# A change to a kernel

A Trainium2 kernel in raw Bass. Each change is traced through the code before it is run; then its result is given, and at the end why.

## The inputs

From the reference program:

~~~python
kernel_name = 'mk_gnn_ffn_d2_gnn_r8_33c9d3'
~~~

The reference program's inputs, by name, type and shape:

~~~text
x: float32 [6250, 256]
src: int32 [106250]
dst: int32 [106250]
L0_gnn_W1: float32 [256, 256]
L0_gnn_b1: float32 [256]
L0_gnn_W2: float32 [256, 256]
L0_gnn_b2: float32 [256]
L0_gnn_prelu_a: float32 []
L0_ffn_W_ih: float32 [1024, 256]
L0_ffn_W_hh: float32 [1024, 256]
L0_ffn_b_ih: float32 [1024]
L0_ffn_b_hh: float32 [1024]
L0_ffn_W_lin: float32 [2, 256]
L0_ffn_b_lin: float32 [2]
L0_ffn_fw_att: float32 [1, 256]
L0_ffn_bw_att: float32 [1, 256]
L1_gnn_W: float32 [8, 256, 32]
L1_gnn_a: float32 [8, 64]
L1_ffn_router_w1: float32 [256, 128]
L1_ffn_router_b1: float32 [128]
L1_ffn_router_w2: float32 [128, 6]
L1_ffn_router_b2: float32 [6]
L1_ffn_expert_w1: float32 [6, 256, 256]
L1_ffn_expert_b1: float32 [6, 256]
L1_ffn_expert_w2: float32 [6, 256, 256]
L1_ffn_expert_b2: float32 [6, 256]
L1_ffn_expert_w3: float32 [6, 256, 256]
L1_ffn_expert_b3: float32 [6, 256]
~~~

## The kernel

This version passes the check below. Parts that the changes do not touch are left out, as marked.

~~~python
from contextlib import ExitStack
import concourse.bass as bass
from concourse import mybir
F32 = mybir.dt.float32
I32 = mybir.dt.int32
BF16 = mybir.dt.bfloat16
F32R = mybir.dt.float32r
ALU = mybir.AluOpType
ACT = mybir.ActivationFunctionType
AX = mybir.AxisListType
P = 128
N = 6250
D = 256
NB = 49
NP_ = NB * P
BG = 7
NG = NB // BG
BC = BG * P
E = 106250
TIT = 16
JT = 8
NIT = 52
NT = NIT * TIT
NJ = NT // JT
EP = NT * P
H8 = 8
C = 125
L = 50
BIG = 1.0e30
SETTLED = 4.0e-6
NEXP = 6
HC = BC // 2
T2 = 256
RW = D + 2
REG = 6400
STEPS = 56
NX = 4
XR = NEXP * REG + 512
W1, W2, W3 = 0, 2 * D, 4 * D + 4
B1, B2, B3 = 4 * D, 4 * D + 2, 6 * D + 4
WT = B3 + D
DW = 24
G0 = 50
GS = NJ - G0
FIRST_G = 24
FIRST_D = 17
QS, QT, REACH = 4, 104, 64
QW = REACH + QT + REACH
ND = 5
RELEASED = (5, 11, 17)
ZEROED = (8, 14, 20, 24)
# ... lines 52 to 58 stand in the diff
    def __init__(self, nc, ctx):
        self.nc, self.ctx = nc, ctx
    def sb(self, name, shape, dt=F32):
        return self.ctx.enter_context(self.nc.sbuf_tensor(name, shape, dt))
    def ps(self, name, shape, dt=F32):
        return self.ctx.enter_context(self.nc.psum_tensor(name, shape, dt))
    def sem(self, name):
        Mem.semaphores.append(self.nc.alloc_semaphore(name=name))
        return Mem.semaphores[-1]
def renew_semaphores(nc):
    nc.clear_and_free_semaphores(Mem.semaphores)
    nc.all_engine_barrier()
    Mem.semaphores = []
def blocks_of(t):
    return t.rearrange("(g b p) c -> g p b c", b=BG, p=P)
def in_sevens(t):
    return t[0:NP_, :].rearrange("(g p b) c -> g p b c", b=BG, p=P)
def stage_opening(nc, cst, io, normed, others, flat):
    with ExitStack() as ctx:
        m = Mem(nc, ctx)
        ii = m.sb("c_iota_i", [P, P], I32)
        dst_f = m.sb("c_dst_f", [P, NT])
        dst_i = m.sb("c_dst_i", [P, NT], I32)
        span = m.sb("c_span", [1, NJ + 1])
        own_i, own_p = m.sb("c_own_i", [P, 1], I32), cst["own_p"]
        first_f, apart = m.sb("c_first_f", [P, NJ]), m.sb("c_apart", [P, NJ])
        early, many = m.sb("c_early", [1, NJ + 9]), m.sb("c_many", [1, 1])
        long_run, longest = m.sb("c_long_run", [P, QS, QT]), m.sb("c_longest", [P, 1])
        halos = flat[:, 2 * (NP_ + P):2 * (NP_ + P) + 2 * QS * QW].bitcast(I32)
        near = halos[:, QS * QW:2 * QS * QW].rearrange("p (q c) -> p q c", q=QS)
        is_wide, fixed = m.sb("c_is_wide", [1, 2]), m.sb("c_fixed", [1, NJ])
        ps = m.ps("c_ps", [P, 3, 512])
        xs = [flat[:, g * BG * D:(g + 1) * BG * D].rearrange("p (b c) -> p b c", c=D) for g in range(NG)]
        st, mv = m.sb("c_st", [P, 2, BG, 6]), m.sb("c_mv", [P, 2, BG, 2])
        var, std, rstd = (m.sb(f"c_{n}", [P, 2, BG]) for n in ("var", "std", "rstd"))
        x_in = [m.sem(f"c_x_in{g}") for g in range(NG)]
        counted, averaged, inverted = m.sem("c_counted"), m.sem("c_averaged"), m.sem("c_inverted")
        root_in, root_out = m.sem("c_root_in"), m.sem("c_root_out")
        normal, stored, aside = m.sem("c_normal"), m.sem("c_stored"), m.sem("c_aside")
        loaded, iota_ok, zeroed, ident_ok = m.sem("c_loaded"), m.sem("c_iota"), m.sem("c_zeroed"), m.sem("c_ident")
        v, bc, run_v = m.sem("c_v"), m.sem("c_bc"), m.sem("c_run_v")
        haloed, run_out, met = m.sem("c_haloed"), m.sem("c_run_out"), m.sem("c_met")
        block = ctx.enter_context(nc.Block())
        half = NT // 2
        heads = dst_f[0:1, :].rearrange("p (g k) -> p g k", k=JT)[:, :, 0:1].rearrange("p g k -> p (g k)")
        @block.sync
        def _(sp):
            sp.dma_start(dst_i[:], io["dstT"]).then_inc(loaded, 16)
            for n, halo in enumerate((io["src_halo"], io["dst_halo"])):
                sp.dma_start(halos[:, n * QS * QW:(n + 1) * QS * QW], halo).then_inc(haloed, 16)
            for to, view in others:
                sp.dma_start(to, view).then_inc(aside, 16)
            for g in range(NG):
# ... lines 112 to 125 left out
        def _(pool):
# ... lines 127 to 132 left out
            pool.memset(cst["before"][:], 1.0).then_inc(zeroed, 1)
            pool.wait_ge(zeroed, 2)
            pool.affine_select(out=cst["before"][:], in_=cst["before"][:], compare_op=ALU.is_gt, fill=0.0,
                               base=0, pattern=[[1, P]], channel_multiplier=-1).then_inc(ident_ok, 1)
        @block.vector
        def _(dve):
# ... lines 139 to 174 left out
            for h in range(2):
                dve.tensor_tensor(cst["rel"][:, 0, h * half:(h + 1) * half], dst_f[:, h * half:(h + 1) * half],
                                  ps[:, h, 0:half], ALU.subtract).then_inc(v, 1)
# ... lines 178 to 237 left out
        def _(pe):
            pe.wait_ge(v, 5)
            for h in range(2):
                pe.matmul(ps[:, h, 0:half], cst["ones"][0:1, :], dst_f[0:1, h * half:(h + 1) * half], start=True,
# ... lines 242 to 245 left out
def narrow_or_wide(cst, eng, program):
    for flag, joint in ((0, JT), (1, 1)):
        other_case = eng.value_load(cst["wide"][0:1, flag:flag + 1], min_val=0, max_val=1)
        with eng.If(other_case < 1):
# ... lines 250 to 266 left out
        self.flat, self.at = flat, 0
# ... lines 268 to 273 left out
        self.at = at
def stage_row_pass(nc, cst, name, kind, table, to, both, acc, acc_counts, degrees=None, w_from=None, bias_from=None, own=None,
                   builds=False, xt_d=None):
    R, OG, LA, LAG = 3, 3, 2, 3
# ... lines 278 to 291 left out
    with ExitStack() as ctx:
        m = Mem(nc, ctx)
        room = Room(acc[:].rearrange("p k n -> p (k n)"))
        rows = room.take(R * JT * W).rearrange("p (r t c) -> p r t c", r=R, t=JT)
# ... lines 296 to 299 left out
        NX, NY = 2 if builds else 3 if makes else 4, 2 if builds else 4
# ... lines 301 to 304 left out
        part = [m.ps(f"{name}_part{b}", [P, 512]) for b in range(4)]
        fixed = m.ps(f"{name}_fixed", [P, 512])
        iota = fixed[:, 0:P]
        low, high = both[:, :, 0:D], both[:, :, D:2 * D]
        if bias_from is not None:
            bias_row, bias = room.take(D), fixed[:, P:P + D]
        if turns:
            psT = [m.ps(f"{name}_psT{b}", [P, 512]) for b in range(2)]
        parked = []
        if makes:
            w = room.take(2 * D)
            parked.append((w, part[1][:]))
            w = w.rearrange("p (k n) -> p k n", k=2)
            turned_x = [room.take(2 * P).rearrange("p (k n) -> p k n", k=2) for _ in range(2)]
            psY = m.ps(f"{name}_psY", [P, 512])
            y = [room.take(D) for _ in range(NY)]
        if kind != "edge":
            bent_low = room.take(D)
        if kind == "mid":
            fill = room.take(NT // 2)
            by_block = room.take(P)[0:NB, :]
            deg, total, upto, none = (room.take(NB) for _ in range(4))
        if kind == "last":
            at_node = [room.take(2 * D) for _ in range(3)]
            parked += [(at_node[0], part[1][:]), (at_node[1], psT[0][:])]
            at_node = [t.rearrange("p (c n) -> p c n", c=2) for t in at_node]
            row = [room.take(D) for _ in range(2)]
            xt = [room.take(2 * P).rearrange("p (k n) -> p k n", k=2) for _ in range(2)]
            st, mv = room.take(6), [room.take(2) for _ in range(2)]
            var, std = ([room.take(1) for _ in range(2)] for _ in range(2))
            rstd = room.take(1)
        if builds:
            place = m.sb(f"{name}_place", [P, QS, QT], I32)
            room.skip_to(2 * (NP_ + P))
            spent = acc_flat[:, room.at:room.at + 4 * QS * QW + 2 * QS * QT]
            src_i, dst_i, key, apart = (room.take(QS * QW).bitcast(I32).rearrange("p (q c) -> p q c", q=QS)
                                        for _ in range(4))
            again, times = (room.take(QS * QT).rearrange("p (q c) -> p q c", q=QS) for _ in range(2))
            again_i = room.take(QS * QT).bitcast(I32).rearrange("p (q c) -> p q c", q=QS)
            times_out = room.take(QS * QT // 2).bitcast(BF16).rearrange("p (q c) -> p q c", q=QS)
            staged = spent[:, 0:CR * BG * P // 2].bitcast(BF16).rearrange("p (r c) -> p r c", r=CR)
            sums = spent[:, CR * BG * P // 2:CR * BG * P // 2 + BG * P]
            total_sum = [spent[:, CR * BG * P // 2 + BG * P + u * P:CR * BG * P // 2 + BG * P + (u + 1) * P]
                         for u in range(2)]
            raw += [room.take(2 * D + 4) for _ in range(2)]
            deg_col, deg_row = room.take(32), [room.take(32) for _ in range(ND)]
            at = CR * BG * P // 2 + BG * P + 2 * P
            at += 2 * (NP_ + P)
            ring_end, in_rows = counts_flat[:, at:at + BG * P], counts_flat[:, 0:(NG - WR + 1) * BG * P]
        else:
            ring_end = counts_flat[:, room.at:room.at + BG * P]
            room.take(BG * P)
            staged = room.take(CR * BG * P // 2).bitcast(BF16).rearrange("p (r c) -> p r c", r=CR)
# ... lines 358 to 364 stand in the diff
        widened = m.sem(f"{name}_widened")
        halved, lowered, held, cleared, onehot_ready = sems("halved lowered held cleared onehot_ready")
        raw_ready, v, scaled, g_stored = sems("raw_ready v scaled g_stored")
        d_stored = m.sem(f"{name}_d_stored")
        ready, turned_out = sems("ready turned_out", turns)
        made_out = m.sem(f"{name}_made_out") if makes else None
        node_in = sems("node_in0 node_in1 node_in2", last)
        std_in, std_ready, x1_ready = sems("std_in std_ready x1_ready", last)
        g_turned_in, d_turned_in = sems("g_turned_in d_turned_in", last)
        deg_in, deg_turned, deg_v, filled, fill_stored = sems("deg_in deg_turned deg_v filled fill_stored", mid)
        keyed, placed, a_summed, column_ready = sems("keyed placed a_summed column_ready", builds)
        zero_in = sems("zero_in0 zero_in1 zero_in2 zero_in3", builds)
        scattered = sems("scattered0 scattered1 scattered2 scattered3", builds)
        spelt, spread, picked_ready, picked_used = sems("spelt spread picked_ready picked_used")
        alone_ready, alone_summed, alone_added = sems("alone_ready alone_summed alone_added")
        moved, counted_up, copied, steps = sems("moved counted_up copied steps")
        block = ctx.enter_context(nc.Block())
        def opens_next(k):
            return k + 1 < GS and at_g[k + 1] - at_g[k] <= 3
        def whole(win):
            return builds and win < LONG
        def chunk(n):
            win, c = divmod(n, NG)
            slot = c if whole(win) else (n - (LONG * NG if builds else 0)) % WR
            if slot < WR - 1:
                return ring[:, slot, :]
            if not whole(win):
                return ring_end
            return in_rows[:, (slot - WR + 1) * BG * P:(slot - WR + 2) * BG * P]
        def in_parts(i):
            return items[i][0] == "D" and not whole(items[i][1])
        done = [0]
        for i in range(NI + trailing):
            done.append(done[i] + (2 if i < NI and in_parts(i) else 1))
        def wait_for_part(eng, i):
# ... lines 400 to 405 stand in the diff
        def wait_for_turned_of(eng, i):
            what, k = items[i]
            eng.wait_ge(g_turned_in if what == "G" else d_turned_in, 16 * (k + 1))
        def block_if_wide(i):
            what, k = items[i]
            return k if what == "D" else min(DW + k, NB - 1)
        def window_registers(eng_type, first_j, n):
            return nc.values_load_multi_w_load_instructions(cst["window"][0:1, G0 + first_j:G0 + first_j + n],
                                                            engines=[eng_type], min_val=0, max_val=NP_)[1]
        def starts_of(eng_type):
            held_regs = {}
            def start(i):
                what, k = items[i]
                if what == "D":
                    return k * P
                if k not in held_regs:
                    held_regs.clear()
                    n = min(8, GS - k)
                    for u, reg in enumerate(window_registers(eng_type, k, n)):
                        held_regs[k + u] = reg
                return held_regs[k]
            return start
        @block.sync
        def _(sp):
            def load_chunk(n):
                win, c = divmod(n, NG)
                if builds and c == 0:
                    for q in range(sum(win >= r for r in RELEASED) + 1):
                        sp.wait_ge(scattered[q], 16 * QT)
                if n >= CR:
                    sp.wait_ge(widened, n - CR + 1)
                if builds and n >= CR:
                    sp.wait_ge(a_summed, n - CR + 1)
                sp.dma_start(staged[:, n % CR, :], counted[win, :, c * BG * P:(c + 1) * BG * P]).then_inc(a_in[n % CR], 16)
            if makes:
                sp.dma_start(w[:], w_from).then_inc(w_in, 16)
            if bias_from is not None:
                sp.dma_start(bias_row[:], bias_from).then_inc(w_in, 16)
            if not builds:
                for n in range(CR):
                    load_chunk(n)
            for g in range(NG):
                sp.dma_start(low[:, g * BG:(g + 1) * BG], blocks_of(table[0:NP_, :])[g]).then_inc(x_in[g], 16)
            for n in range(0 if builds else CR, DW * NG):
                load_chunk(n)
        @block.gpsimd
        def _(pool):
            def paced(j):
                return j > (FIRST_G if builds else 0)
            def gather(j):
                if j >= R:
                    wait_for_item(pool, at_g[j - R] if opens_next(j - R) else at_g[j - R + 1])
                if builds and j == FIRST_G:
# ... lines 459 to 470 stand in the diff
                first, end = freed_by(q)
                return QT * (w - first + 1) // (end - first) - 1
            def scatter(q):
                pool.wait_ge(placed, 1)
                for p in range(q + 1):
                    pool.wait_ge(zero_in[p], 16 * (ZEROED[p] - (ZEROED[p - 1] if p else 0)))
                for k in range(QT):
                    pool.indirect_dma_start(cst["counted_flat"], bass.IndirectOffsetOnAxis(place[:, q, k:k + 1], 0),
                                            times_out[:, q, k:k + 1], None, bounds_check=(DW << 20) - 1, oob_is_err=False
                                            ).then_inc(scattered[q], 16)
                    if q:
                        for w in range(*freed_by(q)):
                            if k == heard_behind(q, w):
                                wait_for_item(pool, at_d[w])
            pool.indirect_dma_start(prime[:, 0:D], None, table[0:NP_, :],
                                    bass.IndirectOffsetOnAxis(cst["ids"][:, G0 * JT - 1:G0 * JT], 0)
                                    ).then_inc(prime_in, 16)
            for j in range(FIRST_G if builds else GS):
                gather(j)
            if builds:
                for q in range(QS):
                    scatter(q)
                for j in range(FIRST_G, GS):
                    gather(j)
        @block.scalar
        def _(act):
            stored_at, node_at, turned_at = (starts_of(mybir.EngineType.Activation) for _ in range(3))
            behind = MK if makes else 1
            if kind == "mid":
                act.dma_start(by_block[:], degrees[0:NP_, :].rearrange("(b p) o -> b (p o)", p=P)).then_inc(deg_in, 16)
                act.activation(fill[:], cst["ones"][:, 0:1].to_broadcast([P, NT // 2]), ACT.Copy, scale=-BIG
                               ).then_inc(filled, 1)
                act.wait_ge(filled, 1)
                for q in range(2 * H8):
                    act.dma_start(cst["runs"].rearrange("(p t) h -> p (t h)", p=P)[:, q * NT // 2:(q + 1) * NT // 2], fill[:]
                                  ).then_inc(fill_stored, 16)
            def copy_turned(k):
                b = k % 2
                if kind == "last" and k >= 2:
                    wait_for_turned_of(act, k - 2)
                put = turned_x[b] if makes else xt[b]
                act.activation(put, psT[b][:, 0:D].rearrange("p (k n) -> p k n", k=2), ACT.Copy).then_inc(turned_out, 1)
            def copy_made(k):
                if k >= NY:
                    wait_for_row_of(act, k - NY)
                act.activation(y[k % NY], psT[k % 2][:, D:2 * D], ACT.Copy).then_inc(made_out, 1)
            def store(k):
                if kind == "edge" and not makes:
                    act.wait_ge(scaled, k + 1)
                if makes:
                    act.wait_ge(made_out, k + 1)
                if kind == "last":
                    act.wait_ge(x1_ready, k + 1)
# ... lines 524 to 612 left out
        def _(dve):
# ... lines 614 to 719 left out
            def groups_of_tiles():
# ... lines 721 to 770 left out
                    dve.memset(deg_col, 0.0).then_inc(cleared, 1)
                dve.wait_ge(cleared, 4 if counts else 3)
                for j in range(LA):
                    one_group(j)
                if kind == "mid":
                    count_starts()
                for g in range(NG):
                    dve.wait_ge(halved, g + 1)
                    half = slice(g * BG, (g + 1) * BG)
                    dve.tensor_tensor(low[:, half].bitcast(F32R), low[:, half], high[:, half], ALU.subtract).then_inc(lowered, 1)
                if builds:
                    make_keys()
                def sum_chunks(k):
                    for c in range(NG):
                        n = NG * k + c
                        dve.wait_ge(a_in[n % CR], 16 * (n // CR + 1))
                        if c == 0:
                            continue
                        if c > 1:
                            dve.wait_ge(a_summed, n)
                        before = staged[:, (n - 1) % CR, :] if c == 1 else sums
                        dve.tensor_tensor(sums, before, staged[:, n % CR, :], ALU.add).then_inc(a_summed, 2 if c == 1 else 1)
                    dve.wait_ge(a_summed, NG * k + NG)
                    if k >= 2:
                        wait_for_item(dve, at_d[k - 2] + 1)
                    dve.tensor_reduce(total_sum[k % 2], sums.rearrange("p (b n) -> p n b", n=P), AX.X, ALU.add
                                      ).then_inc(column_ready, 1)
                    dve.wait_ge(column_ready, k + 1)
                for i in range(NI + late):
                    if i < NI and items[i][0] == "G" and items[i][1] + LA < GS:
                        one_group(items[i][1] + LA)
                    if i >= late:
                        finish(i - late)
                    if builds and i < NI and items[i][0] == "D":
                        sum_chunks(items[i][1])
                    if builds and i - late == at_d[LONG - 1]:
                        dve.memset(rows[:, 0:2, :, D:D + 1], 1.0).then_inc(cleared, 1)
                    if builds:
                        for step in range(3 * i + 1, min(3 * i + 4, REACH)):
                            compare(step)
                        if i == REACH // 3:
                            make_places()
            def tiles_alone():
                if kind == "mid":
                    count_starts()
                    dve.wait_ge(fill_stored, 32 * H8)
                if builds:
                    dve.memset(place[:], 1 << 25).then_inc(keyed, 1)
                    dve.wait_ge(keyed, 1)
                    dve.sem_inc(placed, 1)
                else:
                    dve.wait_ge(widened, WR)
                    for n in range(CR):
# ... lines 824 to 830 stand in the diff
                if kind == "last":
                    for b in range(2):
                        dve.wait_ge(node_in[b], 32)
                for n, (at, bank) in enumerate(parked):
                    dve.tensor_copy(bank, at).then_inc(moved, 1)
                    dve.wait_ge(moved, n + 1)
                for bank in (0, 2, 3) if parked else range(4):
                    dve.memset(part[bank][:], 0.0).then_inc(moved, 1)
                dve.memset(acc[:], 0.0).then_inc(alone_added, 1)
                picked, beside = ring[:].rearrange("p c (b n) -> p c b n", n=P), ring[:, 2, 0:P]
                with dve.Fori(0, NT // 4) as n:
                    first = nc.values_load_multi_w_load_instructions(
                        cst["first"][0:1, 0, bass.ds(4 * n, 4)], engines=[mybir.EngineType.DVE], min_val=0,
                        max_val=NP_ - 1)[1]
                    for u in range(4):
                        t = 4 * n + u
                        dve.wait_ge(alone_added, t + 1)
                        dve.tensor_copy(inv[:], cst["ids"][:, bass.ds(t, 1)]).then_inc(steps, 1)
                        dve.wait_ge(steps, 2 * t + 1)
                        dve.tensor_scalar(diag[:], cst["ident"][:], inv[:, 0:1], None, ALU.mult).then_inc(spelt, 1)
                        dve.wait_ge(spread, t + 1)
                        for s in range(NG):
                            if s >= 2:
                                dve.wait_ge(picked_used, NG * t + s - 1)
                            dve.tensor_tensor(picked[:, s % 2].bitcast(F32R),
                                              part[2][:, 0:P].unsqueeze(1).to_broadcast([P, BG, P]),
                                              cst["node_of"][:, s * BG:(s + 1) * BG].unsqueeze(2)
                                              .to_broadcast([P, BG, P]), ALU.is_equal).then_inc(picked_ready, 1)
                        dve.wait_ge(picked_used, NG * t + NG)
                        dve.tensor_copy(x[0], part[3][:, 0:D]).then_inc(steps, 1)
                        dve.wait_ge(steps, 2 * t + 2)
                        dve.tensor_scalar(beside.bitcast(F32R), cst["iota"][:], cst["rel"][:, 0, bass.ds(t, 1)], None,
                                          ALU.is_equal).then_inc(alone_ready, 1)
                        dve.wait_ge(alone_summed, t + 1)
                        a = acc[:, :, bass.ds(first[u], P)]
                        dve.tensor_tensor(a, a, part[0][:, 0:3 * P].rearrange("p (k n) -> p k n", k=3), ALU.add
                                          ).then_inc(alone_added, 1)
                dve.wait_ge(alone_added, NT + 1)
                dve.wait_ge(counted_up, 1)
                base = len(parked) + (3 if parked else 4)
                halves = both[:].rearrange("p b c -> p (b c)").rearrange("p (h k n) -> p h k n", h=2, k=2)
                low_k, high_k = halves[:, 0], halves[:, 1]
                dve.tensor_copy(degree[:], part[0][:, 0:NB]).then_inc(moved, 1)
                dve.tensor_copy(high_k.bitcast(F32R), acc[:, 0:2, 0:NP_]).then_inc(moved, 1)
                dve.wait_ge(moved, base + 2)
                dve.tensor_tensor(low_k.bitcast(F32R), acc[:, 0:2, 0:NP_], high_k, ALU.subtract).then_inc(moved, 1)
                dve.wait_ge(moved, base + 3)
                for at, bank in parked:
                    dve.tensor_copy(at, bank).then_inc(moved, 1)
                dve.wait_ge(moved, base + 3 + len(parked))
                dve.sem_inc(moved, 1)
                finish = finisher(False)
                for i in range(NI + late):
# ... lines 884 to 898 left out
        def _(pe):
            def count_starts():
# ... lines 901 to 903 left out
                pe.matmul(psY[:, 0:NB], cst["ones"][:], deg[:], start=True, stop=True)
                pe.matmul(psT[1][:, 0:NB], cst["before"][:], deg[:], start=True, stop=True).then_inc(deg_turned, 1)
                pe.wait_ge(deg_v, 7)
            def turn(k):
                b = k % 2
                pe.wait_ge(ready, k + 1)
                if k >= 2:
                    pe.wait_ge(turned_out, k - 1)
                frm = x[k % NX] if makes else row[b]
                for h in range(2):
                    ins = pe.transpose(psT[b][:, h * P:(h + 1) * P], frm[:, h * P:(h + 1) * P], cst["ident"][:])
                return ins
            def make(k):
                pe.wait_ge(turned_out, k + 1)
                if k >= 2:
                    pe.wait_ge(made_out, k - 1)
                for h in range(2):
                    ins = pe.matmul(psT[k % 2][:, D:2 * D], turned_x[k % 2][:, h, :], w[:, h, :], start=(h == 0),
                                    stop=(h == 1))
                return ins
            def make_and_turn(i):
                if makes and MK <= i < NI + MK:
                    ins = make(i - MK)
                if turns and LAG <= i < NI + LAG:
                    ins = turn(i - LAG)
                if i >= NI:
                    ins.then_inc(item_done, 1)
            def column_of(i):
                k = items[i][1]
                pe.wait_ge(column_ready, k + 1)
                if k:
                    pe.wait_ge(scaled, at_d[k - 1] + 1)
                pe.matmul(psY[:, 0:1], total_sum[k % 2], cst["ones"][:, 0:1], start=True, stop=True)
            def groups_of_tiles():
                pe.wait_ge(cleared, 4 if counts else 3)
                if kind == "mid":
                    count_starts()
                if makes:
                    pe.wait_ge(w_in, 16 if bias_from is None else 32)
                def open_sum(j, i):
                    pe.wait_ge(onehot_ready, 2 * j + 2)
                    if i >= 4:
                        pe.wait_ge(raw_ready, i - 3)
                    if j == 0:
                        pe.wait_ge(prime_in, 16)
                    frm = rows[:, (j - 1) % R, JT - 1] if j else prime
                    return pe.matmul(part[i % 4][:, 0:D + 1], sel[:, j % OG, :], frm[:, 0:D + 1], start=True, stop=False)
                open_sum(0, at_g[0])
                for i in range(NI):
                    what, k = items[i]
                    follows_d = builds and i and items[i - 1][0] == "D"
                    if what == "G":
                        if k and not opens_next(k - 1):
# ... lines 957 to 963 stand in the diff
                            if t == JT - 1 and follows_d:
                                column_of(i - 1)
                            ins = pe.matmul(part[i % 4][:, 0:D + 1], onehot[:, k % OG, t, :], rows[:, k % R, t, 0:D + 1],
                                            start=False, stop=(t == JT - 1))
                        if opens_next(k):
                            ins = open_sum(k + 1, at_g[k + 1])
                        ins.then_inc(item_done, 1)
                    else:
                        if i >= 4:
                            pe.wait_ge(raw_ready, i - 3)
                        if k == 0:
                            pe.wait_ge(lowered, NG)
                        for c in range(NG):
                            n = NG * k + c
                            pe.wait_ge(widened, n + 1)
                            if c == NG // 2:
                                make_and_turn(i)
                            if c == NG - 1 and follows_d:
                                column_of(i - 1)
                            for b in range(BG):
                                ins = pe.matmul(part[i % 4][:], chunk(n)[:, b * P:(b + 1) * P].bitcast(F32R),
                                                both[:, c * BG + b].bitcast(F32R), start=(c == 0 and b == 0),
                                                stop=(c == NG - 1 and b == BG - 1))
                            if c == NG - WR - 1 and in_parts(i):
                                ins.then_inc(item_done, 1)
                        ins.then_inc(item_done, 1)
                for i in range(NI, NI + trailing):
                    make_and_turn(i)
            def tiles_alone():
                if kind == "mid":
                    count_starts()
                picked, beside = ring[:].rearrange("p c (b n) -> p c b n", n=P), ring[:, 2, 0:P]
                with pe.Fori(0, NT) as t:
                    pe.wait_ge(spelt, t + 1)
                    pe.matmul(part[2][:, 0:P], cst["ones"][:], diag[:], start=True, stop=True).then_inc(spread, 1)
                    for s in range(NG):
                        pe.wait_ge(picked_ready, NG * t + s + 1)
                        for b in range(BG):
                            ins = pe.matmul(part[3][:, 0:D], picked[:, s % 2, b], low[:, s * BG + b, 0:D],
                                            start=(s == 0 and b == 0), stop=(s == NG - 1 and b == BG - 1))
                        ins.then_inc(picked_used, 1)
                    pe.wait_ge(alone_ready, t + 1)
                    for h in range(3):
                        lhs = x[0][:, h * P:(h + 1) * P] if h < 2 else cst["ones"][:]
                        ins = pe.matmul(part[0][:, h * P:(h + 1) * P], lhs, beside, start=True, stop=True)
                    ins.then_inc(alone_summed, 1)
                pe.wait_ge(alone_added, NT + 1)
                for q in range(NB):
                    ins = pe.matmul(part[0][:, q:q + 1], acc[:, 2, q * P:(q + 1) * P], cst["ident"][:, 0:1], start=True,
                                    stop=True)
                ins.then_inc(counted_up, 1)
                pe.wait_ge(moved, 2 * len(parked) + (3 if parked else 4) + 4)
# ... lines 1016 to 1022 stand in the diff
                    pe.wait_ge(copied, i + 1)
                    if i >= 4:
                        pe.wait_ge(raw_ready, i - 3)
                    for h in range(2):
                        ins = pe.transpose(part[i % 4][:, h * P:(h + 1) * P], onehot[:, i % 2, h], cst["ident"][:])
                    if in_parts(i):
                        ins.then_inc(item_done, 1)
                        pe.wait_ge(widened, NG * k + NG)
                    q = block_if_wide(i)
                    pe.matmul(part[i % 4][:, D:D + 1], cst["ident"][:], degree[:, q:q + 1], start=True, stop=True
                              ).then_inc(item_done, 1)
                for i in range(NI, NI + trailing):
                    make_and_turn(i)
            for flag, program in ((0, groups_of_tiles), (1, tiles_alone)):
                other_case = pe.value_load(cst["wide"][0:1, flag:flag + 1], min_val=0, max_val=1)
                with pe.If(other_case < 1):
                    program()
def batch(t, g):
    return blocks_of(t)[bass.ds(g, 1)].rearrange("a p b c -> (a p) b c")
def each_batch(eng, body):
    with eng.Fori(0, NG // 2) as r:
        for u in range(2):
            body(2 * r + u, u, r)
    body(NG - 1, (NG - 1) % 2, NG // 2)
def stage_nodes(nc, cst, name, make, steps, loads=(), norm=True, keep=None, keep_row=False, hT=None, hT_add=None, proj=None,
                outs=(), rows_too=None, starts=None):
    turns = proj is not None
    with ExitStack() as ctx:
        m = Mem(nc, ctx)
        bufs = [[m.sb(f"{name}_in{i}{u}", [P, BG, D]) for i in range(len(loads))] for u in range(2)]
        pre = [m.sb(f"{name}_pre{u}", [P, BG, D]) for u in range(2)]
        row = [m.sb(f"{name}_row{u}", [P, BG, D]) for u in range(2)] if norm else pre
        tmp = m.sb(f"{name}_tmp", [P, BG, D])
        st, mv, std = m.sb(f"{name}_st", [P, BG, 6]), m.sb(f"{name}_mv", [P, BG, 2]), m.sb(f"{name}_std", [P, BG])
        rstd, var = m.sb(f"{name}_rstd", [P, BG]), m.sb(f"{name}_var", [P, BG])
        psT = [m.ps(f"{name}_psT{i}", [P, 512]) for i in range(2)]
        width = proj.shape[2] if proj is not None else 0
        if proj is not None:
            turned = [m.sb(f"{name}_turned{i}", [P, 2, P]) for i in range(2)]
            psY = [m.ps(f"{name}_psY{i}", [P, 512]) for i in range(2)]
            y = [m.sb(f"{name}_y{u}", [P, BG, width]) for u in range(2)]
        psH = None
        if hT is not None:
            hfix = [m.sb(f"{name}_hfix{u}", [P, 2, BC]) for u in range(2)]
            psH = m.ps(f"{name}_psH", [P, 4, 512])
            hfixed = m.sem(f"{name}_hfixed")
            hturned = m.sem(f"{name}_hturned")
        loaded = [m.sem(f"{name}_loaded{u}") for u in range(2)]
        nv = steps + (5 if norm else 0)
        v = m.sem(f"{name}_v")
        kept = [m.sem(f"{name}_kept{u}") for u in range(2)]
        turn = m.sem(f"{name}_turn")
        turn_out = m.sem(f"{name}_turn_out")
# ... lines 1076 to 1085 left out
        def load(eng, g, u):
            for i, src in enumerate(loads):
                eng.dma_start(bufs[u][i][:], batch(src, g)).then_inc(loaded[u], 16)
# ... lines 1089 to 1290 left out
def stage_sweeps(nc, cst, mem, name, sweeps, skip=0, unless=None, blanks=None):
# ... lines 1292 to 1294 left out
    with ExitStack() as ctx:
# ... lines 1296 to 1321 left out
        def only_if_needed(eng, program):
            if unless is None:
                return program()
            done = eng.value_load(unless[0:1, 0:1], min_val=0, max_val=1)
            with eng.If(done < 1):
                program()
        @block.tensor
        def _(pe):
            def from_inputs(step, u):
                for half in range(2):
                    for q, gate in enumerate(GATES):
                        col = gate * D + half * P
                        for kk in range(2):
                            pe.matmul(ps[u][half][:, q * C:(q + 1) * C], wih[:, kk, col:col + P],
                                      xs[:, kk, bass.ds(step, 1), :].rearrange("p a c -> p (a c)"),
                                      start=(q == 0 and kk == 0), stop=False, skip_group_check=True)
            def program():
                with pe.Fori(0, sweeps) as w:
                    with pe.Fori(0, LS // 2) as r:
                        for u in range(2):
                            from_inputs(2 * (r + R0) + u, u)
                            pe.wait_ge(h_ready[0], w * (LS + 1) + 2 * r + u + 1)
                            for half in range(2):
                                for q, gate in enumerate(GATES):
                                    col = gate * D + half * P
                                    pe.matmul(ps[u][half][:, q * C:(q + 1) * C], whh[:, 0, col:col + P], h[:, 0, :],
                                              start=False, stop=False, skip_group_check=True)
                            pe.wait_ge(h_ready[1], w * (LS + 1) + 2 * r + u + 1)
                            for half in range(2):
                                for q, gate in enumerate(GATES):
                                    col = gate * D + half * P
                                    ins = pe.matmul(ps[u][half][:, q * C:(q + 1) * C], whh[:, 1, col:col + P],
                                                    h[:, 1, :], start=False, stop=(q == 3), skip_group_check=True)
                                ins.then_inc(gates[half], 1)
# ... lines 1356 to 1440 left out
        wt, at = m.sb("hs_wt", [D // H8, H8, D]), m.sb("hs_at", [D // H8, 2, H8])
# ... lines 1442 to 1577 left out
def stage_attention(nc, cst, io, table, x2, to, acc):
# ... lines 1579 to 1583 left out
    with ExitStack() as ctx:
# ... lines 1585 to 1628 left out
        rows_in = [m.sem(f"at_rows_in{i}") for i in range(RB)]
# ... lines 1630 to 1646 left out
        def tiles_in_groups(eng, program, alone_rounds=0):
            for n in range(RB * alone_rounds):
                program(n, n % RB, 3)
            with eng.Fori(alone_rounds, NIT // RB - 1) as r:
# ... lines 1651 to 1725 left out
        def _(pool):
            for t in range(NT):
# ... lines 1728 to 1730 left out
                pool.indirect_dma_start(rows[:, t % AHEAD, :], None, table,
                                        bass.IndirectOffsetOnAxis(cst["ids"][:, t:t + 1], 0)
                                        ).then_inc(rows_in[t % AHEAD // TIT], 16)
        @block.scalar
        def _(act):
            def prepare(n, u, step):
                if step == 3:
                    act.wait_ge(rows_in[u], 4 * TIT * (n - u) + 16 * TIT)
# ... lines 1739 to 1780 left out
        def _(dve):
            def fill():
# ... lines 1783 to 1805 left out
                for q in range(PARTS):
# ... lines 1807 to 1809 left out
                    for h in range(H8):
                        at_q = h * GE + q * GQ
                        before = filled_in[:, at_q - 1:at_q] if q else -BIG
                        dve.tensor_tensor_scan(filled_in[:, at_q:at_q + GQ], group_cut[:, q * GQ:(q + 1) * GQ],
                                               starts[:, h, q * GQ:(q + 1) * GQ], before, ALU.add, ALU.max
# ... lines 1815 to 2128 left out
def stage_route(nc, cst, io, x3, xs_d, plan, weights):
    NF = 4
    with ExitStack() as ctx:
# ... lines 2132 to 2147 left out
        gone, odd, half = (m.sb(f"ro_{n}", [1, STEPS + NX]) for n in ("gone", "odd", "half"))
# ... lines 2149 to 2230 left out
        def _(pe):
# ... lines 2232 to 2260 left out
            def rank(g):
# ... lines 2262 to 2265 left out
                pe.matmul(psc[:, 0, :], cst["before"][:], flat, start=True, stop=True)
# ... lines 2267 to 2278 left out
        def _(dve):
# ... lines 2280 to 2400 left out
            step(dve.tensor_reduce(half[:].unsqueeze(2), evens[:], AX.X, ALU.add))
            step(dve.tensor_tensor(odd[:], gone[:], half[:], ALU.subtract))
            for to, count in (("even", half), ("odd", odd)):
# ... lines 2404 to 2413 left out
def stage_experts(nc, cst, xs_d, plan, allw, out):
    with ExitStack() as ctx:
# ... lines 2416 to 2479 left out
        def _(act):
# ... lines 2481 to 2488 left out
            def bend(s, u, ps, to, made, ready, used, col):
# ... lines 2490 to 2492 left out
                for half in range(2):
                    act.activation(to[u][:, half, :], ps[u][:, half, :], ACT.Relu,
                                   bias=cur[u][:, col + half:col + half + 1]).then_inc(ready, 1)
# ... lines 2496 to 2548 left out
        def _(pe):
# ... lines 2550 to 2559 left out
            def layer(s, u, ps, at, src, ready_in, need, free, made):
                pe.wait_ge(ready_in, need)
                pe.wait_ge(free, 2 * s + 2)
                for half in range(2):
                    for k in range(2):
                        col = at + k * D + half * P
                        ins = pe.matmul(ps[u][:, half, :], cur[u][:, col:col + P], src[u][:, k, :], start=(k == 0),
# ... lines 2567 to 2587 left out
def build(nc, io, out):
# ... lines 2589 to 2591 left out
    with ExitStack() as ctx:
        m = Mem(nc, ctx)
        cst = {
            "ident": m.sb("ident", [P, P]), "before": m.sb("before", [P, P]), "iota": m.sb("iota", [P, P]), "ones": m.sb("ones", [P, P]),
# ... lines 2596 to 2717 left out
~~~

## The check

Each version is built for the chip and then run in the instruction-level simulator with its race detector on. The run must end, and the outputs must be finite and agree with the reference within bounds. A version can fail by a data race, a semaphore race, a deadlock, NaN or inf, wrong values, a read of memory that it has not written, or a refusal by the build. The simulator fills memory that was never written with NaN and refuses most reads of bytes that still belong to an earlier tile.

## Change 1, to the kernel above

~~~diff
--- before.py
+++ after.py
@@ -52,7 +52,7 @@
 CR = 5
 WR = 5
 LONG = 16
-BURST = 12
+IN_FLIGHT = 2
 XT_PARTS = 5
 class Mem:
     semaphores = []
@@ -358,7 +358,7 @@
         last, mid = kind == "last", kind == "mid"
         def sems(names, used=True):
             return [m.sem(f"{name}_{n}") if used else None for n in names.split()]
-        rows_in = sems("rows_in0 rows_in1 rows_in2")
+        rows_in = [sems(f"even_in{r} odd_in{r}") for r in range(R)]
         item_done, prime_in, w_in = sems("item_done prime_in w_in")
         x_in = [m.sem(f"{name}_x_in{g}") for g in range(NG)]
         a_in = [m.sem(f"{name}_a_in{g}") for g in range(CR)]
@@ -400,6 +400,12 @@
             eng.wait_ge(item_done, done[i + 1] - 1)
         def wait_for_item(eng, i):
             eng.wait_ge(item_done, done[i + 1])
+        def wait_for_rows(eng, j):
+            for half in rows_in[j % R]:
+                eng.wait_ge(half, 16 * (JT // 2) * (j // R + 1))
+        def wait_for_transfer(eng, at):
+            j, k = divmod(at, JT)
+            eng.wait_ge(rows_in[j % R][k % 2], 16 * (JT // 2) * (j // R) + 16 * (k // 2 + 1))
         def wait_for_row_of(eng, i):
             what, k = items[i]
             eng.wait_ge(g_stored if what == "G" else d_stored, per_store * (k + 1))
@@ -459,12 +465,11 @@
                     wait_for_item(pool, at_d[LONG - 1])
                 for k in range(JT):
                     t = (G0 + j) * JT + k
-                    before = j * JT + k - 1
-                    if paced(j) and (before + 1) % BURST == 0:
-                        pool.wait_ge(rows_in[before // JT % R], 16 * JT * (before // JT // R) + 16 * (before % JT + 1))
+                    if paced(j):
+                        wait_for_transfer(pool, j * JT + k - IN_FLIGHT)
                     pool.indirect_dma_start(rows[:, j % R, k, 0:D], None, table[0:NP_, :],
                                             bass.IndirectOffsetOnAxis(cst["ids"][:, t:t + 1], 0)
-                                            ).then_inc(rows_in[j % R], 16)
+                                            ).then_inc(rows_in[j % R][k % 2], 16)
             def freed_by(q):
                 return (RELEASED[q - 2] if q > 1 else 0), RELEASED[q - 1]
             def heard_behind(q, w):
@@ -824,7 +829,7 @@
                         dve.wait_ge(a_in[n], 32)
                 dve.wait_ge(prime_in, 16)
                 for r in range(R):
-                    dve.wait_ge(rows_in[r], 16 * JT)
+                    wait_for_rows(dve, r)
                 dve.wait_ge(halved, NG)
                 if makes:
                     dve.wait_ge(w_in, 16 if bias_from is None else 32)
@@ -957,7 +962,7 @@
                             open_sum(k, i)
                         if builds and k == FIRST_G:
                             pe.wait_ge(cleared, 5)
-                        pe.wait_ge(rows_in[k % R], 16 * JT * (k // R + 1))
+                        wait_for_rows(pe, k)
                         for t in range(JT):
                             if t == JT // 2:
                                 make_and_turn(i)
@@ -1016,7 +1021,7 @@
                 for i in range(NI):
                     what, k = items[i]
                     if what == "G":
-                        pe.wait_ge(rows_in[k % R], 16 * JT * (k // R + 1))
+                        wait_for_rows(pe, k)
                     else:
                         pe.wait_ge(widened, NG * k + (WR if in_parts(i) else NG))
                     make_and_turn(i)
~~~

### Trace

**Step 1. The hunks.**
- Constants: `BURST = 12` goes and `IN_FLIGHT = 2` comes in.
- `rows_in` in `stage_row_pass` changes from three semaphores to three pairs `[even_in{r}, odd_in{r}]`.
- New helpers: `wait_for_rows(eng, j)` and `wait_for_transfer(eng, at)`.
- `gather(j)` on Pool: the wait every 12th transfer becomes a wait before every paced transfer, on the transfer two back. The increment goes to `rows_in[j % R][k % 2]`.
- Vector `tiles_alone`: the wait for the first three groups goes through the helper.
- PE `groups_of_tiles` and PE `tiles_alone`: the per-group wait goes through the helper.
- No buffer, PSUM bank, shape or address changes. The writes to `rows[:, j % R, k, 0:D]` are the same.

**Step 2. Names and scope.** `def sems` stands directly above the new `rows_in` line, and `f"even_in{r} odd_in{r}".split()` gives two semaphores. `R = 3` is set on the first line of the stage. `sems` goes through `m.sem`, which appends to `Mem.semaphores`, so `renew_semaphores` clears the new ones too. Three more semaphores per stage are added. The visible lists of this stage come to roughly 70 at most, and the Trainium skill's overview gives 256 per core. Remaining uses of `BURST`: none is printed. Lines 1728-1730 in the attention loop are left out, so nothing can be said of them.

**Step 3. Do the full-group counts match?** `JT = 8`, so k = 0, 2, 4, 6 add 16 each to the even semaphore and k = 1, 3, 5, 7 to the odd one, 64 each per group. `16 * (JT // 2) * (j // R + 1)` gives 64 for j = 0, 1, 2; 128 for j = 3; 576 for j = 24 (24 // 3 = 8); and for the last group j = 53 (`GS = 104 - 50 = 54`) 53 // 3 = 17, so 1152. Slot 2 serves j = 2, 5, ..., 53, which is 18 groups, and 18 * 64 = 1152. The counts agree exactly.

**Step 4. Paced waits, non-building stage.** `paced(j)` is j > 0.
- j = 0: no wait; 8 transfers in flight, four on each semaphore of slot 0.
- j = 1, k = 0: `at` = 6, divmod (0, 6), `rows_in[0][0] >= 0 + 16 * 4` = 64, the sum of everything issued there.
- j = 1, k = 1: `at` = 7, `rows_in[0][1] >= 64`, likewise.
- j = 1, k = 2: `at` = 8, (1, 0), `rows_in[1][0] >= 16`; only one transfer was issued on it.
- j = 1, k = 7: `at` = 13, (1, 5), odd, 16 * 3 = 48, with three issued.
- Last, j = 53, k = 7: `at` = 429, (53, 5), `rows_in[2][1] >= 64 * 17 + 48` = 1136; issued so far on it 17 * 4 + 3 = 71 transfers, 71 * 16 = 1136.

No threshold is ever negative, since the smallest `at` is 6.

**Step 5. Could increments of different transfers meet one wait?** The DMA page of the Trainium skill warns that two DMAs in flight on one semaphore can fill a partial count. Here the wait for transfer k-2 is on the same parity as k, and stands in Pool order just before k is issued. So at the wait, the count demanded equals all increments issued on that semaphore. A lower total cannot reach it. The two transfers in flight are of opposite parity and therefore on different semaphores. At a group boundary k = 0 waits on slot (j-1) and its k = 6, again the last one issued there. This hazard does not arise.

**Step 6. Building stage.** `paced` is j > 24. Groups 0 to 24 go out without transfer waits, four per semaphore, and only the full 64 multiples are awaited by PE. j = 25, k = 0 gives `at` = 198, (24, 6), `rows_in[0][0] >= 64 * 8 + 64` = 576, the full sum for groups 0, 3, ..., 24. k = 1 gives 576 on the odd one. k = 2 gives `at` = 200, (25, 0), `rows_in[1][0] >= 64 * 8 + 16` = 528; groups 1 to 22 gave 8 * 64 = 512, plus one. The scatters sit between group 23 and group 24 and use `scattered[q]`, untouched.

**Step 7. Can group j+3 raise a semaphore before the readers of group j waited?** `gather(j)` begins with `wait_for_item(pool, at_g[j - R] ...)`. The item's `then_inc(item_done, 1)` follows PE's `wait_for_rows(pe, k)` and the matmuls over `rows[:, k % R, t]`. Increments for j+3 therefore come after the PE wait for j, and after its reads. With no `opens_next`, the wait is on `at_g[j - R + 1]`, which covers the later `open_sum` reading `rows[:, (j - 1) % R, JT - 1]`. That matmul needs no wait of its own, because PE has waited for both halves of group j-1 earlier in its order.

**Step 8. `tiles_alone`.** Vector runs `wait_for_rows(dve, r)` for r = 0, 1, 2, needing 64 on all six semaphores. Pool issues groups 0 to 2 without any item wait (`j >= R` is false), and paced ones only need earlier transfers to land, so this ends. Group 3 needs item 0; PE gives it after `moved` reaches its final value, which Vector raises after this wait. Order holds. PE's own `wait_for_rows(pe, k)` there keeps the old place, and `item_done` follows it, so Pool is released for the next group as before.

**Step 9. Could the added Pool waits close a cycle?** Each one waits only for a DMA Pool has already issued, and a DMA needs nothing from another engine. Only `wait_for_item` couples engines, and it is unmoved. PE at group k needs transfers of k only; Pool reaches those once item k-3 or k-2 is done. No new edge appears.

**Step 10. Were waits lost with the burst test?** The old wait at each twelfth transfer demanded all transfers so far on one slot. The new one proves every transfer up to two back has landed, since each parity is chained. Nothing else hung on it: Vector's `memset` of `rows[:, 0:2, :, D:D + 1]` writes a column no gather touches, and PE's `wait_ge(cleared, 5)` remains.

**Step 11. Weighing.** The riskiest new access is the partial wait on a semaphore shared by several transfers. It is closed by `wait_for_transfer(pool, j * JT + k - IN_FLIGHT)`, with the distance 2 equal to the parity period, so the count asked is all that was issued. The remaining doubt is an unseen use of `BURST` or of the old `rows_in` form. The forecast is a pass.

Verdict before the run: it passes the check (chance of passing: 90 in 100).

### Result

The version passed the check. It also gave the right result on a Trainium2 chip.

## Why change 1 passed

A near version failed with a semaphore race:

~~~text
SemaphoreRace: Pool (I-2879) waits for semaphore $125 s1_rows_in0 >= 1136, which can be met by Pool (I-2854) (incremented it to 1040), Pool (I-2857) (incremented it to 1056), Pool (I-2860) (incremented it to 1072), Pool (I-2863) (incremented it to 1088), Pool (I-2866) (incremented it to 1104), Pool (I-2869) (incremented it to 1120), Pool (I-2872) (incremented it to 1136) and also by Pool (I-2857) (incremented it to 1056), Pool (I-2860) (incremented it to 1072), Pool (I-2863) (incremented it to 1088), Pool (I-2866) (incremented it to 1104), Pool (I-2869) (incremented it to 1120), Pool (I-2872) (incremented it to 1136), Pool (I-2875) (incremented it to 1152): on hardware the wait may pass afte [cut]
~~~

From that version to this one (the hunks that bear on the fault; 3 others are left out):

~~~diff
--- before.py
+++ after.py
@@ -359,5 +359,5 @@
         def sems(names, used=True):
             return [m.sem(f"{name}_{n}") if used else None for n in names.split()]
-        rows_in = sems("rows_in0 rows_in1 rows_in2")
+        rows_in = [sems(f"even_in{r} odd_in{r}") for r in range(R)]
         item_done, prime_in, w_in = sems("item_done prime_in w_in")
         x_in = [m.sem(f"{name}_x_in{g}") for g in range(NG)]
@@ -401,4 +401,10 @@
         def wait_for_item(eng, i):
             eng.wait_ge(item_done, done[i + 1])
+        def wait_for_rows(eng, j):
+            for half in rows_in[j % R]:
+                eng.wait_ge(half, 16 * (JT // 2) * (j // R + 1))
+        def wait_for_transfer(eng, at):
+            j, k = divmod(at, JT)
+            eng.wait_ge(rows_in[j % R][k % 2], 16 * (JT // 2) * (j // R) + 16 * (k // 2 + 1))
         def wait_for_row_of(eng, i):
             what, k = items[i]
@@ -460,10 +466,9 @@
                 for k in range(JT):
                     t = (G0 + j) * JT + k
-                    before = j * JT + k - IN_FLIGHT
                     if paced(j):
-                        pool.wait_ge(rows_in[before // JT % R], 16 * JT * (before // JT // R) + 16 * (before % JT + 1))
+                        wait_for_transfer(pool, j * JT + k - IN_FLIGHT)
                     pool.indirect_dma_start(rows[:, j % R, k, 0:D], None, table[0:NP_, :],
                                             bass.IndirectOffsetOnAxis(cst["ids"][:, t:t + 1], 0)
-                                            ).then_inc(rows_in[j % R], 16)
+                                            ).then_inc(rows_in[j % R][k % 2], 16)
             def freed_by(q):
                 return (RELEASED[q - 2] if q > 1 else 0), RELEASED[q - 1]
~~~

The easiest place to break is the Pool wait for a transfer two back, with the one after it still in flight. The near version put all eight transfers of a group on one semaphore. Its message prints a wait on `s1_rows_in0` for 1136, while I-2875 takes the count to 1152. By the printed formula, 1136 = 128 * 8 + 16 * 7: k = 6 of group 24, awaited before group 25, k = 0, with k = 7 already issued. Increments of k = 7 can stand in for missing ones of an earlier transfer.

Now `.then_inc(rows_in[j % R][k % 2], 16)` splits by parity, and `wait_for_transfer(pool, j * JT + k - IN_FLIGHT)` goes back exactly one parity period. At the same point it asks 64 * 8 + 64 = 576 of the even semaphore, which is everything issued on it; k = 7 counts on the odd one. No other set of increments reaches 576.

The kernel before the change was protected by `before = j * JT + k - 1`: its wait also covered everything issued on the slot.

The rule is the Trainium skill's DMA page (two DMAs in flight sharing a semaphore can satisfy a partial count); the message reports the same hazard. This version was also right on the chip; the near version's chip run is not shown.

The trace in hindsight. The forecast was right; step 5 decided it, with step 6's 576 at the near version's failing point.

Step 5, "The two transfers in flight", is false at the first paced wait: before group 1, k = 0, all eight transfers of group 0 may be in flight. Its all-issued count still holds.

Step 9, "Only `wait_for_item` couples engines", is false: `pool.wait_ge(placed, 1)` waits for Vector. Its "Pool reaches those once item k-3 or k-2 is done" is also false for group 24 of the building stage, which comes after the scatters and `wait_for_item(pool, at_d[LONG - 1])`; the change moves none of these waits.

Step 10's reason, "since each parity is chained", does not hold at group 1, k = 0: the count waited for there takes in only the even transfers.

Step 8's "Group 3 needs item 0" rests on left-out item lists. The result settles the open doubt about leftover uses of `BURST` or the old `rows_in` form.

To carry over. When a change lets DMAs stay in flight behind a partial semaphore wait, check at each wait that the threshold equals everything already issued on that semaphore, or that each increment beyond it is ordered after the wait or after the increments it counts; splitting by k % 2 achieves this here because the wait goes back two transfers.
